# A change to a kernel

A Trainium2 kernel in raw Bass. Each change is traced through the code before it is run; then its result is given, and at the end why.

## The inputs

From the reference program:

~~~python
kernel_name = 'mk_decoder_preln_d2_seqx_r4_66f58d'
~~~

The reference program's inputs, by name, type and shape:

~~~text
x: float32 [8, 512, 256]
ctx_1024: float32 [8, 512, 256]
mask_BxS2_bf1: bool [8, 512]
L0_attn_q_w: float32 [256, 256]
L0_attn_q_b: float32 [256]
L0_attn_k_w: float32 [256, 256]
L0_attn_k_b: float32 [256]
L0_attn_v_w: float32 [256, 256]
L0_attn_v_b: float32 [256]
L0_attn_pk_w: float32 [256, 256]
L0_attn_pk_b: float32 [256]
L0_attn_pv_w: float32 [256, 256]
L0_attn_pv_b: float32 [256]
L0_xattn_W_q: float32 [256, 256]
L0_xattn_W_kv: float32 [256, 512]
L0_xattn_W_c: float32 [256, 256]
L0_ffn_w_gate: float32 [1024, 256]
L0_ffn_w_up: float32 [1024, 256]
L0_ffn_w_down: float32 [256, 1024]
L1_attn_W_qkv: float32 [256, 3072]
L1_attn_W_out: float32 [1024, 256]
L1_xattn_Wq: float32 [256, 256]
L1_xattn_bq: float32 [256]
L1_xattn_Wk: float32 [256, 256]
L1_xattn_bk: float32 [256]
L1_xattn_Wv: float32 [256, 256]
L1_xattn_bv: float32 [256]
L1_xattn_Wo: float32 [256, 256]
L1_xattn_bo: float32 [256]
L1_ffn_router_W: float32 [256, 8]
L1_ffn_router_b: float32 [8]
L1_ffn_W1: float32 [8, 256, 1024]
L1_ffn_b1: float32 [8, 1024]
L1_ffn_W2: float32 [8, 1024, 256]
L1_ffn_b2: float32 [8, 256]
~~~

## The kernel

This version passes the check below. Parts that the changes do not touch are left out, as marked.

~~~python
from contextlib import ExitStack
import math
import numpy as np
import concourse.bass as bass
from concourse import mybir
F32 = mybir.dt.float32
BF16 = mybir.dt.bfloat16
F32R = mybir.dt.float32r
I32 = mybir.dt.int32
U32 = mybir.dt.uint32
U8 = mybir.dt.uint8
ALU = mybir.AluOpType
ACT = mybir.ActivationFunctionType
AX = mybir.AxisListType
P = 128
B, T, C = 8, 512, 256
NT = T // P
KC = C // P
NX = B * NT
H = 16
# ... lines 21 to 24 left out
    def __init__(self, sem, per, before=0):
        self.sem, self.per, self.before = sem, per, before
# ... lines 27 to 37 left out
class Space:
    def __init__(self, nc, ctx, name):
        self.nc, self.ctx, self.name, self.sems = nc, ctx, name, []
    def sb(self, name, shape, dt=F32):
        return self.ctx.enter_context(self.nc.sbuf_tensor(f"{self.name}_{name}", shape, dt))
    def ps(self, name, shape, dt=F32):
        return self.ctx.enter_context(self.nc.psum_tensor(f"{self.name}_{name}", shape, dt))
    def sem(self, name):
        self.sems.append(self.ctx.enter_context(self.nc.semaphore(f"{self.name}_{name}")))
        return self.sems[-1]
# ... lines 48 to 57 left out
def spread_attention(nc, name, x_mem, consts, wq_d, wk_d, wv_d, wo_d, ctx_d, rope, mask_d):
    D, R, PAIRS, GROUPS = 16, 2, H // 2, H // 4
# ... lines 60 to 65 left out
    SLOTS, BANKS, PTS = 3, 2, 10
    ident = consts["ident"]
    scale = float(D) ** -0.5
    at = {}
# ... lines 70 to 116 left out
        for part in range(KC):
            start[("qk", 0, n, part)] = t + 0.1 * part
    for m, t in enumerate((-29.2, -28.5)):
        for part in range(2):
# ... lines 121 to 123 left out
    def in_order(kinds, when=lambda st: at[st]):
        return sorted((st for st in at if st[0] in kinds), key=when)
    def counted(steps):
        return {st: n + 1 for n, st in enumerate(steps)}
    def finishing(steps):
        return [st for st in steps if st[0] not in last_part or st[3] == last_part[st[0]]]
    RINGED = ("norm", "qk", "rot", "v", "turn", "back", "out", "mt")
    BY_ACT = ("norm", "qk", "v", "back", "value")
    ACT_DMA = [("stack", 0, 0, 3), ("mdma", 0, 0)]
    pe_steps = in_order(RINGED + ("max", "exact", "value"))
    nth_full = counted(finishing([st for st in pe_steps if st[0] in RINGED]))
# ... lines 135 to 143 left out
    for n, st in enumerate(pe_steps):
        if st[0] in ("max", "exact"):
# ... lines 146 to 154 left out
    for st in pe_steps:
        if st[0] in ("max", "exact"):
# ... lines 157 to 159 left out
    def soon(st, lag):
        return min(at[st] + lag, next_use.get(st, 1e9) - 0.01)
    act_steps = in_order(("exact", "htok", "high", "mt") + BY_ACT)
    act_steps = sorted(act_steps + ACT_DMA, key=lambda st: -28.95 if st[0] == "stack" else at[st])
    act_steps = [st for st in act_steps if st in finishing(act_steps) and (st[0] != "value" or st[3] == NT - 1)]
    dve_kinds = ("rot", "turn", "out", "mt")
    dve_steps = finishing(in_order(("max", "stat") + dve_kinds, lambda st: soon(st, 0.3) if st[0] in dve_kinds else at[st]))
    dve_steps = sorted(dve_steps + [("cosine", 0, 0), ("rope", 0, 0), ("init", 0, 0), ("cast", 0, 0)],
                       key=lambda st: soon(st, 0.3) if st[0] in dve_kinds else at[st])
    nth_act = counted([st for st in act_steps if st[0] in BY_ACT])
    nth_dve = counted([st for st in dve_steps if st[0] in dve_kinds])
# ... lines 171 to 173 left out
    pool_steps = in_order(("root", "rope", "mall"))
# ... lines 175 to 177 left out
    pt_slot, pt_freed, pt_free = {}, {}, [(n, None) for n in range(PTS)]
    for st in pe_steps:
# ... lines 180 to 185 left out
    with ExitStack() as ctx:
        s = Space(nc, ctx, name)
        h_tok = x_mem[:, 0:NT, :]
        hT, cT = s.sb("hT", [P, KC, T]), s.sb("cT", [P, 2, KC, T])
        wq, wk, wv, wo = (s.sb(n, [P, KC, H * D]) for n in ("wq", "wk", "wv", "wo"))
# ... lines 191 to 197 left out
        PT = s.sb("PT", [P, PTS, R, T])
        V = s.sb("V", [P, 2, NT, H, 2 * D])
        Oraw, O, OT = s.sb("Oraw", [P, 2, T]), s.sb("O", [P, NT, C]), s.sb("OT", [P, KC, T])
        rinv = s.sb("rinv", [P, NT, 4])
        stats, mv, rstd, half, eps = s.sb("stats", [P, NT, 6]), s.sb("mv", [P, NT, 2]), s.sb("rstd", [P, NT]), s.sb("half", [P, NT]), s.sb("eps", [P, NT])
# ... lines 203 to 208 left out
        s_early, s_ones, s_mask, s_wv, s_stack_act, s_mrow_act = (s.sem(n) for n in ("early", "ones", "mask", "wv_in", "stack_act", "mrow_act"))
        s_wk, s_wq, s_rot, s_m8, s_lows = (s.sem(n) for n in ("wk_in", "wq_in", "rot_in", "m8_in", "lows_in"))
        s_ctx = [s.sem(f"ctx{n}") for n in range(2)]
        s_stack, s_mrow = [s.sem(f"stack{g}") for g in range(GROUPS)], [s.sem(f"mrow{g}") for g in range(GROUPS)]
        s_full, s_act, s_dve = s.sem("full"), s.sem("by_act"), s.sem("by_dve")
        s_guarded, s_maxed, s_scored, s_exped, s_valued = (s.sem(n) for n in ("guarded", "maxed", "scored", "exped", "valued"))
        s_stat, s_root, s_htok, s_high, s_mhi, s_inv = (s.sem(n) for n in ("stat", "root", "htok", "high", "mhi", "inv"))
        s_rope, s_mall = s.sem("rope"), s.sem("mall")
# ... lines 217 to 232 left out
        def stack_dmas(eng, g, which, r, parts_of, sem):
            qk = g // 2 * 2 + which
# ... lines 235 to 246 left out
        def pe_program(pe):
# ... lines 248 to 263 left out
            for st in pe_steps:
# ... lines 265 to 339 left out
                elif kind == "qk":
                    kc, c = st[3], n // 2
# ... lines 342 to 435 left out
        def dve_program(dve):
            for st in dve_steps:
# ... lines 438 to 484 left out
                elif kind == "rope":
                    row, low = rows[:, n % 2, :], parts[:, n, 1, :]
# ... lines 487 to 508 left out
        def pool_program(pool):
# ... lines 510 to 515 left out
            for st in pool_steps:
# ... lines 517 to 531 left out
                else:
# ... lines 533 to 556 left out
                    pool.wait_ge(s_high, nth_high[("high", b, n)])
# ... lines 558 to 560 left out
                    pool.tensor_tensor(parts[:, n, 1, :], row, parts[:, n, 0, :].bitcast(F32), ALU.subtract).then_inc(s_rope, 1)
        def sp_program(sp):
            sp.dma_start(m8r[:, :], mask_d).then_inc(s_qmask, 16)
            sp.dma_start(wk[:, :, :], wk_d.rearrange("(k p) n -> p k n", p=P)).then_inc(s_wk, 16)
            sp.dma_start(cT[:, 0, :, :], ctx_d[0].rearrange("(k p) t -> p k t", p=P)).then_inc(s_ctx[0], 16)
# ... lines 566 to 569 left out
            sp.dma_start(wo[:, :, :], wo_d.rearrange("(k p) n -> p k n", p=P)).then_inc(s_load, 16)
# ... lines 571 to 577 left out
            for st in sp_steps:
                kind, b, n = st[:3]
                if kind == "ctx":
                    if b == 0:
                        continue
                    if b >= 2:
                        sp.wait_ge(s_full, max(nth_full[("v", b - 2, 1, 1)], nth_full[("qk", b - 2, 3, KC - 1)]))
                    sp.dma_start(cT[:, b % 2, :, :], ctx_d[b].rearrange("(k p) t -> p k t", p=P)).then_inc(s_ctx[b % 2], 16)
                elif kind == "stack":
                    g, (which, r) = n, ((1, 0), (1, 1), (0, 0), (0, 1))[st[3]]
                    if b and st[3] == 0:
                        sp.wait_ge(s_scored, nth_exact[("exact", b - 1, PER_G * g + PER_G - 1)])
                    if (b, g) == (0, 0):
                        for e in range(2):
                            if which and e == 0:
                                sp.wait_ge(s_high, nth_high[("high", b, which)])
# ... lines 594 to 605 left out
                elif kind == "mdma":
                    sp.wait_ge(s_dve, nth_dve[("mt", b, n)])
# ... lines 608 to 625 left out
def window_attention(nc, name, x_mem, consts, wq_d, wk_d, wv_d, wo_d, ctx_d, rope, bias_d):
    D, R, PAIRS, GROUPS = 16, 2, H // 2, H // 4
# ... lines 628 to 634 left out
    SLOTS, BANKS, PTS = 2, 4, 8
    ident, ident_bf = consts["ident"], consts["ident_bf"]
    scale = float(D) ** -0.5
    def unit(u):
        return u // PER_G * 2 + u % 2, u // 2 % 2
# ... lines 640 to 645 stand in the diff
        for i in range(NT):
            at[("stat", b, i)] = o - 35.4 + i
        at[("root", b, 0)] = o - 31.0
        at[("htok", b, 0)] = o - 29.0
        at[("norm", b, 0)] = o - 25.3
        at[("norm", b, 1)] = o - 23.2
        for n, t in zip(QK_ORDER, (-24.0, -20.0, -16.0, -12.0)):
            for part in range(KC):
                at[("qk", b, n, part)] = o + t + part + 0.5
            at[("rot", b, n)] = o + t + 2.5
# ... lines 656 to 661 stand in the diff
            at[("mt", b, g)] = o + PER_G * g - 3.8
            at[("mdma", b, g)] = o + PER_G * g - 3.0
# ... lines 664 to 666 left out
        for u in range(UNITS):
            at[("cover_exact", b, u)] = o + u
            at[("cover_max", b, u)] = o + u - LEAD + 0.02
            at[("exact", b, u)] = o + u + 0.04
            at[("max", b, u)] = o + u - LEAD + 0.06
        for m, t in enumerate((-13.0, -9.0)):
            for part in range(2):
                at[("v", b, m, part)] = o + t + 0.4 + 0.3 * part
        for c, t in enumerate((18.7, 26.7)):
            at[("back", b, c)] = o + t
        for m, t in enumerate((27.4, 31.4)):
            for part in range(2):
                at[("out", b, m, part)] = o + t + 0.3 * part
    start = {("root", 0, 0): -31.5, ("htok", 0, 0): -31.1, ("root", 1, 0): -31.0, ("htok", 1, 0): -28.3,
             ("init", 0, 0): -31.4, ("cosine", 0, 0): -29.65,
             ("rot", 0, 1): -29.5, ("rope", 0, 1): -29.6, ("high", 0, 1): -29.15,
             ("rot", 0, 0): -29.4, ("rope", 0, 0): -29.0, ("high", 0, 0): -29.0,
             ("rot", 0, 3): -28.2, ("rope", 0, 3): -28.0, ("high", 0, 3): -27.8,
             ("rot", 0, 2): -27.7, ("rope", 0, 2): -27.5, ("high", 0, 2): -26.5, ("cast", 0, 0): -28.9, ("bias", 0, 0): 2.0}
    for c in range(KC):
        start[("norm", 0, c)] = -30.9 + 0.1 * c
    for i in range(NT):
        start[("stat", 0, i)] = -40.0 + i
        start[("stat", 1, i)] = -31.2 + 0.05 * i
    for n, t in ((1, -30.0), (0, -29.8), (3, -28.8), (2, -28.0)):
        for part in range(KC):
            start[("qk", 0, n, part)] = t + 0.1 * part
    for m, t in enumerate((-29.2, -28.5)):
        for part in range(2):
            start[("v", 0, m, part)] = t + 0.1 * part
    at.update(start)
    last_part = {"qk": KC - 1, "v": 1, "out": 1}
    def in_order(kinds, when=lambda st: at[st]):
        return sorted((st for st in at if st[0] in kinds), key=when)
    def counted(steps):
        return {st: n + 1 for n, st in enumerate(steps)}
    def finishing(steps):
        return [st for st in steps if st[0] not in last_part or st[3] == last_part[st[0]]]
    RINGED = ("norm", "qk", "rot", "v", "turn", "back", "out", "mt", "fix")
    BY_ACT = ("norm", "qk", "v", "back", "value")
    ACT_DMA = [("stack", 0, 0, 3), ("mdma", 0, 0)]
    COVERS = ("cover_max", "cover_exact")
    pe_steps = in_order(RINGED + COVERS + ("max", "exact", "value"))
    nth_full = counted(finishing([st for st in pe_steps if st[0] in RINGED]))
    nth_max = counted([st for st in pe_steps if st[0] == "max"])
    nth_exact = counted([st for st in pe_steps if st[0] == "exact"])
    nth_value = counted([st for st in pe_steps if st[0] == "value"])
# ... lines 714 to 719 left out
    for n, st in enumerate(pe_steps):
        if st[0] in COVERS + ("max", "exact"):
            continue
        if first_part(st) == st:
            free = [k for k in range(BANKS) if holder[k] is None or done_part(holder[k]) in set(pe_steps[:n])]
            k = min(free, key=lambda k: used[k])
# ... lines 726 to 730 left out
    for st in pe_steps:
        if st[0] in COVERS:
            st = (st[0][6:],) + st[1:]
            slot[st] = len(seen) % SLOTS
            reused[st] = seen[-SLOTS] if len(seen) >= SLOTS else None
# ... lines 736 to 754 stand in the diff
    pt_slot, pt_freed, pt_free = {}, {}, [(n, None) for n in range(PTS)]
    for st in pe_steps:
        if st[0] == "exact":
            pt_slot[st], pt_freed[st] = pt_free.pop(0)
        elif st[0] == "value":
            _, b, g, k = st
            if k % 2:
                for p in range(2):
                    pt_free.append((pt_slot[("exact", b, PER_G * g + k // 2 * 2 + p)], st))
# ... lines 764 to 771 stand in the diff
        qs, ks = s.sb("qs", [P, PAIRS, T], F32R), s.sb("ks", [P, PAIRS, T], F32R)
        ones = s.sb("ones", [2, T], F32R)
        nmax = s.sb("nmax", [P, 2, 4, 2 * NT])
        mhi, mrow, lows = s.sb("mhi", [64, P], F32R), s.sb("mrow", [64, 2, P], F32R), s.sb("lows", [64, 1])
# ... lines 776 to 787 stand in the diff
        s_load, s_set, s_pad, s_ones, s_init = s.sem("load"), s.sem("set"), s.sem("pad"), s.sem("ones"), s.sem("init")
# ... lines 789 to 800 stand in the diff
            if (b, n) == (0, 0):
                eng.wait_ge(s_early, ROPE - short)
            else:
                eng.wait_ge(s_rope, ROPE * nth_rope[("rope", b, n)] - short)
# ... lines 805 to 813 left out
        def stack_dmas(eng, g, which, r, parts_of, sem):
            qk = g // 2 * 2 + which
            stack = (qs, ks)[which]
            pair = slice(2 * g, 2 * g + 2)
            from_ = slice(64 * (g % 2) + 32 * r, 64 * (g % 2) + 32 * r + 32)
            for j, e in enumerate((0, 0, 1) if which else (0, 1, 0)):
                if e not in parts_of:
                    continue
                eng.dma_start(stack[64 * r + j * D:64 * r + (j + 1) * D, pair, :].bitcast(F32), parts[from_, qk, e, :].bitcast(F32)).then_inc(sem, 16)
# ... lines 823 to 826 left out
                                  mrow[32 * e + 8 * r:32 * e + 8 * r + 8, g % 2, :].bitcast(F32)).then_inc(sem, 16)
        def pe_program(pe):
# ... lines 829 to 835 stand in the diff
                return W[:, bank[st], :]
            def free_slot(st):
# ... lines 838 to 844 left out
            for st in pe_steps:
                kind, b, n = st[:3]
                if kind in COVERS:
# ... lines 848 to 851 left out
                    for r in range(R):
                        rows_r = slice(HALF * r, HALF * r + HALF)
# ... lines 854 to 856 left out
                elif kind == "max":
# ... lines 858 to 862 left out
                    for i in range(2):
                        q0 = (2 * t + i) * P
                        k0 = max(q0 - P, 0)
                        for r in range(R):
                            rows_r = slice(HALF * r, HALF * r + QROWS)
# ... lines 868 to 870 left out
                elif kind == "exact":
# ... lines 872 to 900 left out
                elif kind == "value":
# ... lines 902 to 905 left out
                    if g == 0 and k % 2 == 0:
                        pe.wait_ge(s_act, nth_act[("v", b, k // 2, 1)])
                    pe.wait_ge(s_exped, nth_exact[("exact", b, PER_G * g + k // 2 * 2 + 1)])
                    q0, qn = k * P, min(2 * P, T - k * P)
                    from_ = 2 * P * (k % 2) + 2 * P - qn
                    for j in range(4):
                        p, r = j // 2, j % 2
                        m = pe.matmul(dst[32 * j:32 * j + 32, q0:q0 + qn], V[:, b % 2, k, 4 * g + j, :],
                                      PT[:, pt_slot[("exact", b, PER_G * g + k // 2 * 2 + p)], r, from_:from_ + qn],
                                      start=(k == 0), stop=(k == NT - 1), skip_group_check=True)
                    m.then_inc(s_valued, 1)
                elif kind == "turn":
                    dst = free_bank(st)
                    pe.wait_ge(s_act, nth_act[("value", b, n, NT - 1)])
# ... lines 920 to 922 left out
                elif kind == "back":
                    dst = free_bank(st)
                    pe.wait_ge(s_dve, nth_dve[("turn", b, 2 * n + 1)])
                    for i in range(NT):
                        m = pe.transpose(dst[:, i * P:(i + 1) * P], O[:, i, n * P:(n + 1) * P], ident)
                    m.then_inc(s_full, 1)
                elif kind == "out":
# ... lines 930 to 932 left out
                    if i == 0:
                        if b == 0:
                            pe.wait_ge(s_load, 16)
                        pe.wait_ge(s_act, nth_act[("back", b, KC - 1)])
                    for c in range(KC):
                        m = pe.matmul(dst[:, part * C:(part + 1) * C], OT[:, c, i * P:(i + 1) * P], wo[:, c, :],
# ... lines 939 to 945 left out
                        m = pe.transpose(dst[:, i * P:(i + 1) * P], h_tok[:, i, n * P:(n + 1) * P], ident)
                    m.then_inc(s_full, 1)
# ... lines 948 to 964 stand in the diff
                    dst = free_bank(st)
                    pe.wait_ge(s_act, nth_act[("qk", b, n, KC - 1)])
# ... lines 967 to 969 left out
                elif kind == "v":
                    part = st[3]
                    if b == 0:
# ... lines 973 to 987 stand in the diff
                if kind == "exact":
                    act.wait_ge(s_scored, nth_exact[st])
                    if pt_freed[st]:
# ... lines 991 to 996 stand in the diff
                    before = ("turn", b, n - 2) if n >= 2 else ("turn", b - 1, n + 2)
                    if before in nth_full:
                        act.wait_ge(s_full, nth_full[before])
                    act.copy(Oraw[:, n % 2, :], src).then_inc(s_act, 1)
                elif kind == "mt":
                    act.wait_ge(s_full, nth_full[st])
                    if nth_mhi[st] > 1:
                        act.wait_ge(s_dve, nth_dve[("mt", b, n - 1) if n else ("mt", b - 1, GROUPS - 1)])
                    act.copy(mhi[:, :], src[0:64, 0:P]).then_inc(s_mhi, 1)
                elif kind == "htok":
                    act.wait_ge(s_root, 4 * (b + 1))
                    if b:
                        act.wait_ge(s_full, nth_full[("norm", b - 1, KC - 1)])
                    for i in range(NT):
                        act.activation(h_tok[:, i, :], x_mem[:, NT + b * NT + i, :], ACT.Identity, bias=shift[:, i:i + 1],
                                       scale=rstd[:, i:i + 1]).then_inc(s_htok, 1)
                elif kind == "norm":
# ... lines 1014 to 1020 stand in the diff
                    if before in at:
                        roped(act, *before[1:])
# ... lines 1023 to 1027 left out
                    act.activation(rows[:, n % 2, :], src, ACT.Identity, bias=bqk[:, KC + c:KC + c + 1] if n % 2 else bqs[:, c:c + 1],
                                   scale=1.0 if n % 2 else scale).then_inc(s_act, 1)
                elif kind == "high":
# ... lines 1031 to 1034 left out
                    act.copy(parts[:, n, 0, :], rows[:, n % 2, :]).then_inc(s_high, 1)
                elif kind == "v":
                    act.wait_ge(s_full, nth_full[st])
                    if b >= 2:
                        act.wait_ge(s_valued, nth_value[("value", b - 2, GROUPS - 1, 2 * n + 1)])
                    act.copy(V[:, b % 2, 2 * n:2 * n + 2, :, 0:D], src.rearrange("p (i h d) -> p i h d", i=2, d=D)).then_inc(s_act, 1)
                elif kind == "stack":
                    act.wait_ge(s_high, nth_high[("high", b, 0)])
                    for r in range(R):
                        stack_dmas(act, 0, 0, r, (0,), s_stack_act)
                elif kind == "mdma":
                    act.wait_ge(s_dve, nth_dve[("mt", b, n)])
                    maxima_dmas(act, n, s_mrow_act)
                elif kind == "back":
                    act.wait_ge(s_full, nth_full[st])
                    if b:
                        act.wait_ge(s_full, nth_full[("out", b - 1, 1, 1)])
                    act.copy(OT[:, n, :], src).then_inc(s_act, 1)
        def dve_program(dve):
            for st in dve_steps:
                kind, b, n = st[:3]
                src = W[:, bank[first_part(st)], :] if first_part(st) in bank else None
                if kind == "max":
                    g = n // PER_G
                    before = ("mt", b, g - 2) if g >= 2 else ("mt", b - 1, g + 2)
                    if n % PER_G == 0 and before in nth_full:
                        dve.wait_ge(s_full, nth_full[before])
# ... lines 1062 to 1068 left out
                elif kind == "wide":
                    dve.wait_ge(s_bqk, 16)
                    dve.tensor_copy(bvs[:, :, :], bqk[:, 2 * KC:3 * KC].unsqueeze(2).to_broadcast([P, KC, P])).then_inc(s_wide, 1)
                elif kind == "fix":
# ... lines 1073 to 1078 stand in the diff
                    dve.bn_stats(stats[:, n, :], x_mem[:, NT + b * NT + n, :]).then_inc(s_stat, 1)
                    if n == NT - 1:
                        dve.wait_ge(s_stat, 2 * NT * b + NT)
# ... lines 1082 to 1089 left out
                elif kind == "mt":
# ... lines 1091 to 1096 left out
                    dve.scalar_tensor_tensor(out=mrow[:, n % 2, :], in0=mhi[:, :].bitcast(F32), scalar=lows[:, 0:1], in1=src[0:64, 0:P],
                                             op0=ALU.mult, op1=ALU.add).then_inc(s_dve, 1)
                elif kind == "rot":
                    if b == 0:
                        dve.wait_ge(s_rot, 48)
                    dve.wait_ge(s_full, nth_full[st])
                    before = ("rope", b, n - 2) if n >= 2 else ("rope", b - 1, n + 2)
                    if before in at:
                        roped(dve, *before[1:])
                    dve.tensor_tensor(rsin[:, n % 2, :], src, sin[:, :], ALU.mult).then_inc(s_dve, 1)
                elif kind == "cosine":
                    dve.wait_ge(s_rot, 48)
                    dve.wait_ge(s_act, nth_act[("qk", b, n, KC - 1)])
                    dve.tensor_tensor(parts[:, n, 1, :].bitcast(F32), rows[:, n % 2, :], cos[:, :], ALU.mult).then_inc(s_early, 1)
                elif kind == "rope":
                    row, low = rows[:, n % 2, :], parts[:, n, 1, :]
                    dve.wait_ge(s_early, 1)
                    dve.wait_ge(s_dve, nth_dve[("rot", b, n)])
                    dve.tensor_tensor(row, low.bitcast(F32), rsin[:, n % 2, :], ALU.add).then_inc(s_early, 1)
                    dve.wait_ge(s_early, 2)
                    dve.wait_ge(s_high, nth_high[("high", b, n)])
                    dve.wait_ge(s_early, ROPE - 1)
                    dve.tensor_tensor(low, row, parts[:, n, 0, :].bitcast(F32), ALU.subtract).then_inc(s_early, 1)
                elif kind == "turn":
                    dve.wait_ge(s_full, nth_full[st])
                    if b:
                        dve.wait_ge(s_full, nth_full[("back", b - 1, n // 2)])
                    if nth_turn[st] > 1:
                        dve.wait_ge(s_dve, nth_dve[("turn", b, n - 1) if n else ("turn", b - 1, GROUPS - 1)])
# ... lines 1126 to 1128 left out
                    dve.tensor_tensor(O[:, :, n * 4 * D:(n + 1) * 4 * D].rearrange("p i (j d) -> p i j d", d=D), src4[:, :, :, 0:D],
                                      rinv[:, :, :].unsqueeze(3).to_broadcast([P, NT, 4, D]), ALU.mult).then_inc(s_dve, 1)
                elif kind == "out":
                    dve.wait_ge(s_full, nth_full[st])
                    dve.wait_ge(s_bias, b + 1)
                    xt = x_mem[:, NT + b * NT + 2 * n:NT + b * NT + 2 * n + 2, :]
                    dve.tensor_tensor(xt, src.rearrange("p (i c) -> p i c", c=C), xt, ALU.add).then_inc(s_dve, 1)
        def pool_program(pool):
            for t, value in ((eps, EPS), (half, -0.5), (minus, -1.0)):
# ... lines 1138 to 1142 left out
            for st in pool_steps:
                kind, b, n = st[:3]
                if kind == "root":
# ... lines 1146 to 1149 left out
                    pool.wait_ge(s_root, 4 * b + 1)
                    pool.tensor_tensor(rstd[:, :], rstd[:, :], half[:, :], ALU.pow).then_inc(s_root, 1)
                    pool.wait_ge(s_root, 4 * b + 2)
# ... lines 1153 to 1158 stand in the diff
                    xt = x_mem[:, NT + b * NT:NT + (b + 1) * NT, :]
                    pool.tensor_tensor(xt, xt, bo[:, :].unsqueeze(1).to_broadcast([P, NT, C]), ALU.add).then_inc(s_bias, 1)
                else:
# ... lines 1162 to 1164 left out
                    pool.wait_ge(s_act, nth_act[("qk", b, n, KC - 1)])
                    if (b, n) == (0, 1):
                        turned = parts[:, n, 1, :].bitcast(F32)
                    else:
                        turned = row
                        pool.wait_ge(s_dve, nth_dve[("rot", b, n)])
                    pool.tensor_tensor(turned, row, cos[:, :], ALU.mult).then_inc(s_rope, 1)
                    pool.wait_ge(s_rope, base + 1)
                    if (b, n) == (0, 1):
                        pool.wait_ge(s_dve, nth_dve[("rot", b, n)])
                    pool.tensor_tensor(row, turned, rsin[:, n % 2, :], ALU.add).then_inc(s_rope, 1)
                    pool.wait_ge(s_rope, base + 2)
                    pool.wait_ge(s_high, nth_high[("high", b, n)])
                    if b:
                        for g in (n // 2 * 2, n // 2 * 2 + 1):
# ... lines 1180 to 1187 stand in the diff
            sp.dma_start(band32, consts["window_band"]).then_inc(s_band, 16)
            sp.dma_start(lows[:, :], consts["lows_d"]).then_inc(s_lows, 16)
            sp.dma_start(bo[:, :], bias_d[1].unsqueeze(0).partition_broadcast(P)).then_inc(s_bo, 16)
            sp.dma_start(wo[:, :, :], wo_d.rearrange("(k p) n -> p k n", p=P)).then_inc(s_load, 16)
# ... lines 1192 to 1195 left out
            for st in sp_steps:
                kind, b, n = st[:3]
                if kind == "ctx":
# ... lines 1199 to 1206 stand in the diff
                        sp.wait_ge(s_scored, nth_exact[("exact", b - 1, PER_G * g + PER_G - 1)])
                    if (b, g) == (0, 0):
                        for e in range(2):
                            if which and e == 0:
                                sp.wait_ge(s_high, nth_high[("high", b, which)])
# ... lines 1212 to 1219 left out
                elif kind == "mdma":
                    sp.wait_ge(s_dve, nth_dve[("mt", b, n)])
# ... lines 1222 to 1239 left out
class SelfBuffers:
    def __init__(self, s):
        self.high = [s.sb(n, [P, KC, H * 64], F32R) for n in ("wq", "wk", "wv")]
        self.low = [s.sb(n, [P, KC, H * 64], F32R) for n in ("wq_lo", "wk_lo", "wv_lo")]
        self.wo = s.sb("wo", [P, H * 64 // P, C])
        self.hT_hi, self.hT_lo = s.sb("hT_hi", [P, KC, T], F32R), s.sb("hT_lo", [P, KC, T], F32R)
        self.nmax, self.ones_r, self.ones = s.sb("nmax", [P, NT, P]), s.sb("ones_r", [P, P], F32R), s.sb("ones", [P, 64])
        self.half, self.eps, self.minus = (s.sb(n, [P, NT]) for n in ("half", "eps", "minus"))
def self_attention(nc, x_mem, consts, buffers):
    D = 64
# ... lines 1250 to 1297 left out
    RINGED = ("q", "k", "v", "norm", "mt", "sum", "out")
    def drained_by(kind):
        return "act" if kind in ("v", "mt") else "dve"
    counted = {"ring": lambda kind: kind in RINGED,
# ... lines 1302 to 1304 left out
    for kind in ("exact", "max", "av", "sum"):
        counted[kind] = lambda k, kind=kind: k == kind
# ... lines 1307 to 1319 left out
    BANKS = 3
    with ExitStack() as ctx:
        s = Space(nc, ctx, "self1")
        h_tok = x_mem[:, 0:NT, :]
        (wq, wk, wv), (wq_lo, wk_lo, wv_lo), wo = buffers.high, buffers.low, buffers.wo
        hT_hi, hT_lo, nmax, ones_r, ones = buffers.hT_hi, buffers.hT_lo, buffers.nmax, buffers.ones_r, buffers.ones
        half, eps, minus = buffers.half, buffers.eps, buffers.minus
# ... lines 1327 to 1329 left out
        PT = s.sb("PT", [P, NT, 2, T])
        U = s.sb("U", [P, 2, 2, T])
        Oraw, rcp = s.sb("Oraw", [P, 2, T]), s.sb("rcp", [P, T])
        OT = s.sb("OT", [P, NC, T])
# ... lines 1334 to 1581 left out
    def __init__(self, s, tensor, banks, steps, drained_by, before=None, start=(), banks_of=None):
        self.tensor, self.banks, self.steps = tensor, banks, steps
        self.before = before or self
# ... lines 1585 to 1589 left out
        for st, e in zip(steps, self.who):
# ... lines 1591 to 1615 left out
    def wait_full(self, eng, it, st, iterations=0):
        self.full.wait(eng, it, self.place[st] + 1 + iterations * self.full.per)
    def wait_drained(self, eng, it, st, iterations=0):
# ... lines 1619 to 1621 left out
BAND = LOOKBACK + P
GONE = -3e38
def band_attention(nc, x_mem, consts, a):
# ... lines 1625 to 1641 left out
    with ExitStack() as ctx:
# ... lines 1643 to 1647 left out
        hT_hi, hT_lo = s.sb("hT_hi", [P, KC, T], F32R), s.sb("hT_lo", [P, KC, T], F32R)
        b3, b3s, bvv = s.sb("b3", [P, 3 * KC]), s.sb("b3s", [P, KC]), s.sb("bvv", [P, 2 * C])
        table = s.sb("table", [P, 4 * BAND + 2 * P + 1])
        h_tok, hT = s.sb("h_tok", [P, NT, C]), s.sb("hT", [P, KC, T])
# ... lines 1652 to 1654 left out
        bias = table[:, 0:2 * BAND].rearrange("p (n k) -> p n k", n=2)
# ... lines 1656 to 1662 left out
        E = s.sb("E", [P, NT, BAND])
# ... lines 1664 to 1667 left out
        half, eps = s.sb("half", [P, NT]), s.sb("eps", [P, NT])
# ... lines 1669 to 1680 left out
        s_stat = Loop(s.sem("stat"), 2 * NT, 2 * NT)
# ... lines 1682 to 1736 left out
        def tensor_steps(pe, b, order, ring):
            for kind, n in order:
                if kind == "proj":
                    if n == 0:
                        ring.wait_drained(pe, b, ("norm", KC - 1), -1)
                    dst, cols = ring.free_bank(pe, b, (kind, n)), slice(n * P, (n + 1) * P)
# ... lines 1743 to 1754 left out
                elif kind == "v":
                    dst, cols = ring.free_bank(pe, b, (kind, n)), slice(n * P, (n + 1) * P)
# ... lines 1757 to 1965 left out
INNER = 1024
FC = INNER // P
def ternary_ffn(nc, x_mem, consts, a, following):
    ident = consts["ident"]
    KEEP = 4
    with ExitStack() as ctx:
# ... lines 1972 to 1974 left out
        wq = {n: s.sb("wq_" + n, [P, 2 * INNER], BF16) for n in names}
        part, mean, winv = s.sb("part", [P, 3]), s.sb("mean", [P, 3]), s.sb("winv", [P, 3])
        ones, magic, minus = s.sb("ones", [P, P]), s.sb("magic", [P, 1]), s.sb("minus", [P, 1])
        half, eps = s.sb("half", [P, NT]), s.sb("eps", [P, NT])
# ... lines 1979 to 1991 left out
        D, X = s.ps("D", [P, 512]), s.ps("X", [P, 512])
# ... lines 1993 to 1997 left out
        s_stat, s_root, s_h0, s_h, s_sx, s_fgu = (s.sem(n) for n in ("stat", "root", "h0", "h", "sx", "fgu"))
# ... lines 1999 to 2003 left out
        s_raw, s_wo, s_high, s_low, s_fset = s.sem("raw"), s.sem("wo"), s.sem("high"), s.sem("low"), s.sem("following_set")
        s_nturned, s_nhigh, s_nlow = s.sem("next_turned"), s.sem("next_high"), s.sem("next_low")
        raw = sized[:, :].rearrange("p (k n) -> p k n", k=KC)
# ... lines 2007 to 2012 left out
        with nc.Block() as block:
# ... lines 2014 to 2170 left out
            def _(dve):
# ... lines 2172 to 2177 left out
                def stat(n, tiles):
# ... lines 2179 to 2281 left out
            def _(pool):
                def root(n):
# ... lines 2284 to 2305 left out
                def split(n, k):
                    high, low = following.high[n], following.low[n]
# ... lines 2308 to 2345 left out
SLOTS = NX + EXPERTS - 1
# ... lines 2347 to 2364 left out
        at = NT * XROW
# ... lines 2366 to 2406 left out
def route(s, x_rows, consts, a, m):
    ident, sorted_rows = consts["ident"], consts["sorted_rows"]
    E, G = EXPERTS, len(GROUPS)
    MOST, N_SLOTS = max(t1 - t0 for t0, t1 in GROUPS), SLOTS + AHEAD
    stats, mv = s.sb("stats", [P, NX, 6]), s.sb("mv", [P, NX, 2])
    half, eps, minus = s.sb("half", [P, MOST]), s.sb("eps", [P, MOST]), s.sb("minus", [P, MOST])
    h, hT = m.route_h, m.route_hT
# ... lines 2414 to 2424 left out
    offset, limit, step_, wide = s.sb("offset", [P, E]), s.sb("limit", [P, E]), s.sb("step", [P, E]), s.sb("wide", [P, E, E])
# ... lines 2426 to 2447 left out
    def pool_program(pool):
        def root(g):
# ... lines 2450 to 2475 left out
    def dve_program(dve):
# ... lines 2477 to 2481 left out
        def stat(g):
# ... lines 2483 to 2609 left out
    def act_program(act):
# ... lines 2611 to 2619 left out
        def copy(m):
            act.wait_ge(s_turned, m + 1)
            if m >= 2:
                act.wait_ge(s_logit, 2 * m - 2)
            act.copy(hT[:, m % 2, :], TR[:, m % 2, :]).then_inc(s_copied, 1)
# ... lines 2625 to 2646 left out
def experts(s, consts, a, out, m):
# ... lines 2648 to 2655 left out
    s_turned, s_moved, s_first, s_act, s_dve, s_second, s_y = (s.sem(n) for n in ("turned_x", "moved", "first", "by_act", "by_dve", "second", "y"))
# ... lines 2657 to 2889 left out
def rotation_tables():
    D = C // H
# ... lines 2892 to 2899 left out
    half = D // 2
# ... lines 2901 to 2908 left out
def spread_order():
    D = C // H
# ... lines 2911 to 2986 left out
~~~

## The check

Each version is built for the chip and then run in the instruction-level simulator with its race detector on. The run must end, and the outputs must be finite and agree with the reference within bounds. A version can fail by a data race, a semaphore race, a deadlock, NaN or inf, wrong values, a read of memory that it has not written, or a refusal by the build. The simulator fills memory that was never written with NaN and refuses most reads of bytes that still belong to an earlier tile.

## Change 1, to the kernel above

~~~diff
--- before.py
+++ after.py
@@ -640,6 +640,8 @@
     at = {}
     at[("wide", 0, 0)] = -7.5
     at[("fix", 0, 0)] = -2.5
+    at[("w_hi", 0, 0)] = -20.0
+    at[("w_lo", 0, 0)] = -19.5
     for b in range(B):
         o = UNITS * b
         at[("ctx", b, 0)] = o - 36.0
@@ -656,6 +658,9 @@
             at[("rope", b, n)] = o + t + 3.0
             at[("high", b, n)] = o + t + 5.0
         at[("bias", b, 0)] = o - 8.0
+        if b:
+            at[("ctx_hi", b, 0)] = o - 32.0
+            at[("ctx_lo", b, 0)] = o - 31.6
         for g in range(GROUPS):
             for s4 in range(4):
                 at[("stack", b, g, s4)] = o + PER_G * g - 12.7 + 0.6 * s4
@@ -736,19 +741,20 @@
             seen.append(st)
     def soon(st, lag):
         return min(at[st] + lag, next_use.get(st, 1e9) - 0.01)
-    act_steps = in_order(("exact", "htok", "high", "mt") + BY_ACT)
+    act_steps = in_order(("exact", "htok", "high", "mt", "ctx_hi", "w_hi") + BY_ACT)
     act_steps = sorted(act_steps + ACT_DMA, key=lambda st: -28.95 if st[0] == "stack" else at[st])
     act_steps = [st for st in act_steps if st in finishing(act_steps) and (st[0] != "value" or st[3] == NT - 1)]
     dve_kinds = ("rot", "turn", "out", "mt", "fix")
-    dve_steps = finishing(in_order(("max", "stat", "wide") + dve_kinds, lambda st: soon(st, 0.3) if st[0] in dve_kinds else at[st]))
+    dve_steps = finishing(in_order(("max", "stat", "wide", "norm") + dve_kinds, lambda st: soon(st, 0.3) if st[0] in dve_kinds else at[st]))
+    dve_steps = [st for st in dve_steps if st[:2] != ("norm", 0)]
     dve_steps = sorted(dve_steps + [("cosine", 0, 0), ("rope", 0, 0), ("init", 0, 0), ("cast", 0, 0)],
-                       key=lambda st: soon(st, 0.3) if st[0] in dve_kinds else at[st])
+                       key=lambda st: soon(st, 0.3) if st[0] in dve_kinds + ("norm",) else at[st])
     nth_act = counted([st for st in act_steps if st[0] in BY_ACT])
-    nth_dve = counted([st for st in dve_steps if st[0] in dve_kinds])
+    nth_dve = counted([st for st in dve_steps if st[0] in dve_kinds + ("norm",)])
     nth_high = counted([st for st in act_steps if st[0] == "high"])
     nth_mhi = counted([st for st in act_steps if st[0] == "mt"])
     nth_turn = counted([st for st in dve_steps if st[0] == "turn"])
-    pool_steps = in_order(("root", "rope", "bias"))
+    pool_steps = in_order(("root", "rope", "bias", "ctx_lo", "w_lo"))
     pool_steps.remove(("rope", 0, 0))
     nth_rope = counted([st for st in pool_steps if st[0] == "rope"])
     sp_steps = [st for st in in_order(("ctx", "stack", "mdma")) if st not in ACT_DMA + [("stack", 0, 0, 1)]]
@@ -764,8 +770,11 @@
     with ExitStack() as ctx:
         s = Space(nc, ctx, name)
         h_tok = x_mem[:, 0:NT, :]
-        hT, cT = s.sb("hT", [P, KC, T]), s.sb("cT", [P, 2, KC, T])
-        wq, wk, wv, wo = (s.sb(n, [P, KC, H * D]) for n in ("wq", "wk", "wv", "wo"))
+        hT_hi, hT_lo, cT_hi, cT_lo = (s.sb(n, sh, F32R) for n, sh in (("hT_hi", [P, KC, T]), ("hT_lo", [P, KC, T]),
+                                                                      ("cT_hi", [P, KC, T]), ("cT_lo", [P, KC, T])))
+        high = [s.sb(n, [P, KC, H * D], F32R) for n in ("wq_hi", "wk_hi", "wv_hi")]
+        low = [s.sb(n, [P, KC, H * D], F32R) for n in ("wq_lo", "wk_lo", "wv_lo")]
+        cT, wo = s.sb("cT", [P, KC, T]), s.sb("wo", [P, KC, H * D])
         cos, sin, turnm = s.sb("cos", [P, T]), s.sb("sin", [P, T]), s.sb("turnm", [P, P])
         rows, rsin = s.sb("rows", [P, 2, T]), s.sb("rsin", [P, 2, T])
         parts = s.sb("parts", [P, NQK, 2, T], F32R)
@@ -776,12 +785,15 @@
         PT = s.sb("PT", [P, PTS, R, T])
         V = s.sb("V", [P, 2, NT, H, 2 * D])
         Oraw, O, OT = s.sb("Oraw", [P, 2, T]), s.sb("O", [P, NT, C]), s.sb("OT", [P, KC, T])
+        hT0 = O[:, :, :].rearrange("p i c -> p (i c)").rearrange("p (k t) -> p k t", k=KC)
         rinv = s.sb("rinv", [P, NT, 4])
         stats, mv, rstd, half, eps = s.sb("stats", [P, NT, 6]), s.sb("mv", [P, NT, 2]), s.sb("rstd", [P, NT]), s.sb("half", [P, NT]), s.sb("eps", [P, NT])
         minus, shift = s.sb("minus", [P, NT]), s.sb("shift", [P, NT])
         bqk, bqs = s.sb("bqk", [P, 3 * KC]), s.sb("bqs", [P, KC])
         bvs, bo = s.sb("bvs", [P, KC, P]), s.sb("bo", [P, C])
         band = s.sb("band", [P, 2, 4, 2 * P], BF16)
+        raw = PT[:, PTS - 2:PTS, :, :].rearrange("p s r t -> p (s r t)")
+        wq, wk, wv = (raw[:, n * KC * C:(n + 1) * KC * C].rearrange("p (k n) -> p k n", k=KC) for n in range(3))
         band32 = PT[:, 0:2, :, :].rearrange("p h r (i c) -> p h (r i) c", i=2)
         S = s.ps("S", [P, SLOTS, R, 512])
         W = s.ps("W", [P, BANKS, 512])
@@ -789,12 +801,12 @@
         s_early, s_wv, s_stack_act, s_mrow_act = (s.sem(n) for n in ("early", "wv_in", "stack_act", "mrow_act"))
         s_wk, s_wq, s_rot, s_lows, s_bqk, s_bo = (s.sem(n) for n in ("wk_in", "wq_in", "rot_in", "lows_in", "bqk_in", "bo_in"))
         s_band, s_cast, s_bqs, s_wide, s_bias = s.sem("band_in"), s.sem("cast"), s.sem("bqs"), s.sem("wide"), s.sem("bias")
-        s_ctx = [s.sem(f"ctx{n}") for n in range(2)]
+        s_ctx = s.sem("ctx")
         s_stack, s_mrow = [s.sem(f"stack{g}") for g in range(GROUPS)], [s.sem(f"mrow{g}") for g in range(GROUPS)]
         s_full, s_act, s_dve = s.sem("full"), s.sem("by_act"), s.sem("by_dve")
         s_guarded, s_maxed, s_scored, s_exped, s_valued = (s.sem(n) for n in ("guarded", "maxed", "scored", "exped", "valued"))
         s_stat, s_root, s_htok, s_high, s_mhi, s_inv = (s.sem(n) for n in ("stat", "root", "htok", "high", "mhi", "inv"))
-        s_rope = s.sem("rope")
+        s_rope, s_ctx_hi, s_ctx_lo, s_w_hi, s_w_lo = (s.sem(n) for n in ("rope", "ctx_hi", "ctx_lo", "w_hi", "w_lo"))
         NDMA, FEWER = 12 * 16, 0
         ROPE = 3
         def roped(eng, b, n, short=0):
@@ -829,7 +841,7 @@
             def free_bank(st):
                 before = emptied[st]
                 if before:
-                    if before[0] in BY_ACT:
+                    if before[0] in BY_ACT and before not in nth_dve:
                         pe.wait_ge(s_act, nth_act[before])
                     else:
                         pe.wait_ge(s_dve, nth_dve[before])
@@ -948,17 +960,30 @@
                 elif kind == "qk":
                     kc, c = st[3], n // 2
                     dst = free_bank(st) if kc == 0 else W[:, bank[first_part(st)], :]
-                    if n % 2:
-                        if b == 0:
+                    cols = slice(c * P, (c + 1) * P)
+                    if b == 0:
+                        if n % 2:
                             pe.wait_ge(s_wk, 16)
-                        pe.wait_ge(s_ctx[b % 2], 16 * (b // 2 + 1))
-                        w, src = wk, cT[:, b % 2, kc, :]
+                            pe.wait_ge(s_ctx, 16)
+                            w, src = wk, cT[:, kc, :]
+                        else:
+                            pe.wait_ge(s_wq, 16)
+                            pe.wait_ge(s_act, nth_act[("norm", b, KC - 1)])
+                            w, src = wq, hT0[:, kc, :]
+                        m = pe.matmul(dst, w[:, kc, cols], src, start=(kc == 0), stop=(kc == KC - 1))
                     else:
-                        if b == 0:
-                            pe.wait_ge(s_wq, 16)
-                        pe.wait_ge(s_act, nth_act[("norm", b, KC - 1)])
-                        w, src = wq, hT[:, kc, :]
-                    m = pe.matmul(dst, w[:, kc, c * P:(c + 1) * P], src, start=(kc == 0), stop=(kc == KC - 1))
+                        if b == 1:
+                            pe.wait_ge(s_w_lo, 3)
+                        if n % 2:
+                            pe.wait_ge(s_ctx_lo, b)
+                            hi, lo = cT_hi[:, kc, :], cT_lo[:, kc, :]
+                        else:
+                            pe.wait_ge(s_dve, nth_dve[("norm", b, KC - 1)])
+                            hi, lo = hT_hi[:, kc, :], hT_lo[:, kc, :]
+                        w_hi, w_lo = high[n % 2][:, kc, cols], low[n % 2][:, kc, cols]
+                        pe.matmul(dst, w_hi, hi, start=(kc == 0), stop=False)
+                        pe.matmul(dst, w_hi, lo, start=False, stop=False)
+                        m = pe.matmul(dst, w_lo, hi, start=False, stop=(kc == KC - 1))
                     if kc == KC - 1:
                         m.then_inc(s_full, 1)
                 elif kind == "rot":
@@ -973,15 +998,22 @@
                         pe.wait_ge(s_wv, 16)
                     dst = free_bank(st) if part == 0 else W[:, bank[first_part(st)], :]
                     i = 2 * n + part
+                    if b:
+                        pe.wait_ge(s_ctx_lo, b)
                     for kc in range(KC):
-                        m = pe.matmul(dst[:, part * C:(part + 1) * C], cT[:, b % 2, kc, i * P:(i + 1) * P], wv[:, kc, :],
-                                      start=(kc == 0), stop=(kc == KC - 1))
+                        half, rows_i = dst[:, part * C:(part + 1) * C], slice(i * P, (i + 1) * P)
+                        if b == 0:
+                            m = pe.matmul(half, cT[:, kc, rows_i], wv[:, kc, :], start=(kc == 0), stop=(kc == KC - 1))
+                        else:
+                            pe.matmul(half, cT_hi[:, kc, rows_i], high[2][:, kc, :], start=(kc == 0), stop=False)
+                            pe.matmul(half, cT_hi[:, kc, rows_i], low[2][:, kc, :], start=False, stop=False)
+                            m = pe.matmul(half, cT_lo[:, kc, rows_i], high[2][:, kc, :], start=False, stop=(kc == KC - 1))
                     if part == 1:
                         m.then_inc(s_full, 1)
         act_qk = [st for st in act_steps if st[0] == "qk"]
         def act_program(act):
-            act.dma_start(wq[:, :, :], wq_d.rearrange("(k p) n -> p k n", p=P)).then_inc(s_wq, 16)
-            act.dma_start(wv[:, :, :], wv_d.rearrange("(k p) n -> p k n", p=P)).then_inc(s_wv, 16)
+            act.dma_start(wq, wq_d.rearrange("(k p) n -> p k n", p=P)).then_inc(s_wq, 16)
+            act.dma_start(wv, wv_d.rearrange("(k p) n -> p k n", p=P)).then_inc(s_wv, 16)
             for st in act_steps:
                 kind, b, n = st[:3]
                 src = W[:, bank[first_part(st)], :] if first_part(st) in bank else None
@@ -991,6 +1023,8 @@
                         act.wait_ge(s_valued, nth_value[pt_freed[st]])
                     else:
                         act.wait_ge(s_cast, 1)
+                        if pt_slot[st] >= PTS - 2:
+                            act.wait_ge(s_w_lo, 3)
                     act.activation(PT[:, pt_slot[st], :, :], S[:, slot[st], :, :], ACT.Exp).then_inc(s_exped, 1)
                 elif kind == "value":
                     act.wait_ge(s_valued, nth_value[st])
@@ -1014,7 +1048,15 @@
                     act.wait_ge(s_full, nth_full[st])
                     if b:
                         act.wait_ge(s_full, nth_full[("qk", b - 1, 2, KC - 1)])
-                    act.copy(hT[:, n, :], src).then_inc(s_act, 1)
+                    act.copy((hT_hi if b else hT0)[:, n, :], src).then_inc(s_act, 1)
+                elif kind == "ctx_hi":
+                    act.wait_ge(s_ctx, 16 * (b + 1))
+                    act.wait_ge(s_full, max(nth_full[("v", b - 1, 1, 1)], nth_full[("qk", b - 1, 3, KC - 1)]))
+                    act.copy(cT_hi[:, :, :], cT[:, :, :]).then_inc(s_ctx_hi, 1)
+                elif kind == "w_hi":
+                    act.wait_ge(s_full, max(nth_full[("v", 0, 1, 1)], nth_full[("qk", 0, 2, KC - 1)]))
+                    for t, of in zip(high, (wq, wk, wv)):
+                        act.copy(t[:, :, :], of).then_inc(s_w_hi, 1)
                 elif kind == "qk":
                     act.wait_ge(s_full, nth_full[st])
                     before = ("rope", b, n - 2) if n >= 2 else ("rope", b - 1, n + 2)
@@ -1073,6 +1115,9 @@
                     dve.wait_ge(s_full, nth_full[st])
                     dve.wait_ge(s_bo, 16)
                     dve.tensor_tensor(bo[:, :], src[:, 0:C], bo[:, :], ALU.add).then_inc(s_dve, 1)
+                elif kind == "norm":
+                    dve.wait_ge(s_act, nth_act[st])
+                    dve.tensor_tensor(hT_lo[:, n, :], src, hT_hi[:, n, :].bitcast(F32), ALU.subtract).then_inc(s_dve, 1)
                 elif kind == "stat":
                     if b and n == 0:
                         dve.wait_ge(s_root, 4 * b)
@@ -1153,6 +1198,13 @@
                     pool.tensor_tensor(shift[:, :], mv[:, :, 0], rstd[:, :], ALU.mult).then_inc(s_root, 1)
                     pool.wait_ge(s_root, 4 * b + 3)
                     pool.tensor_tensor(shift[:, :], shift[:, :], minus[:, :], ALU.mult).then_inc(s_root, 1)
+                elif kind == "ctx_lo":
+                    pool.wait_ge(s_ctx_hi, b)
+                    pool.tensor_tensor(cT_lo[:, :, :], cT[:, :, :], cT_hi[:, :, :].bitcast(F32), ALU.subtract).then_inc(s_ctx_lo, 1)
+                elif kind == "w_lo":
+                    pool.wait_ge(s_w_hi, 3)
+                    for t, of, hi in zip(low, (wq, wk, wv), high):
+                        pool.tensor_tensor(t[:, :, :], of, hi[:, :, :].bitcast(F32), ALU.subtract).then_inc(s_w_lo, 1)
                 elif kind == "bias":
                     pool.wait_ge(s_htok, NT * (b + 1))
                     pool.wait_ge(s_dve, nth_dve[("fix", 0, 0)])
@@ -1180,8 +1232,8 @@
                             stacked(pool, b - 1, g)
                     pool.tensor_tensor(parts[:, n, 1, :], row, parts[:, n, 0, :].bitcast(F32), ALU.subtract).then_inc(s_rope, 1)
         def sp_program(sp):
-            sp.dma_start(wk[:, :, :], wk_d.rearrange("(k p) n -> p k n", p=P)).then_inc(s_wk, 16)
-            sp.dma_start(cT[:, 0, :, :], ctx_d[0].rearrange("(k p) t -> p k t", p=P)).then_inc(s_ctx[0], 16)
+            sp.dma_start(wk, wk_d.rearrange("(k p) n -> p k n", p=P)).then_inc(s_wk, 16)
+            sp.dma_start(cT[:, :, :], ctx_d[0].rearrange("(k p) t -> p k t", p=P)).then_inc(s_ctx, 16)
             sp.dma_start(bqk[:, :], bias_d[0]).then_inc(s_bqk, 16)
             for t, d in zip((turnm, sin, cos), rope[::-1]):
                 sp.dma_start(t[:, :], d).then_inc(s_rot, 16)
@@ -1199,8 +1251,10 @@
                     if b == 0:
                         continue
                     if b >= 2:
-                        sp.wait_ge(s_full, max(nth_full[("v", b - 2, 1, 1)], nth_full[("qk", b - 2, 3, KC - 1)]))
-                    sp.dma_start(cT[:, b % 2, :, :], ctx_d[b].rearrange("(k p) t -> p k t", p=P)).then_inc(s_ctx[b % 2], 16)
+                        sp.wait_ge(s_ctx_lo, b - 1)
+                    else:
+                        sp.wait_ge(s_full, max(nth_full[("v", 0, 1, 1)], nth_full[("qk", 0, 3, KC - 1)]))
+                    sp.dma_start(cT[:, :, :], ctx_d[b].rearrange("(k p) t -> p k t", p=P)).then_inc(s_ctx, 16)
                 elif kind == "stack":
                     g, (which, r) = n, ((1, 0), (1, 1), (0, 0), (0, 1))[st[3]]
                     if b and st[3] == 0:
~~~

### Trace

1. The diff, in order.
 - New steps: w_hi at -20, w_lo at -19.5; for b >= 1, ctx_hi at `o - 32.0` and ctx_lo at `o - 31.6`.
 - The ACT list gains ctx_hi and w_hi, the DVE list gains norm for b >= 1, the Pool list gains ctx_lo and w_lo; nth_dve now counts norm.
 - Buffers: hT becomes hT_hi/hT_lo; cT drops to one buffer plus cT_hi/cT_lo; the weights become high/low; hT0 views O; raw wq/wk/wv view PT slots 6 and 7.
 - Semaphores: a single s_ctx, and new s_ctx_hi, s_ctx_lo, s_w_hi, s_w_lo.
 - free_bank sends norm of b >= 1 to s_dve.
 - PE qk and v use three F32R products for b >= 1.
 - The first exps into slots 6 and 7 wait for s_w_lo 3.
 - ACT gains the ctx_hi and w_hi code, and its norm copy now writes hT_hi or hT0; DVE gains norm; Pool gains ctx_lo and w_lo; for b >= 2 SP reloads cT after s_ctx_lo.

2. Do the raw weights fit their alias? Two PT slots hold 2*2*512 = 2048 fp32 per partition; the weights need 3*2*256 = 1536. band32 lies in slots 0 and 1, so they are disjoint. pt_free starts 0..7 and pops from the front, so slots 6 and 7 are first taken with pt_freed None, and that branch waits `s_w_lo, 3`. Pool reads the raw weights until that count. The alias is closed.

3. Is hT0 over O safe? ACT norm(0) writes it, PE reads it in qk(0,0) and qk(0,2), and DVE writes O first in turn(0,0). That turn waits for nth_full of the turn, which PE signals after those qk steps in its in-order matmul stream. The PSUM page of the Trainium skill says that MATMULs start and complete in program order. Closed.

4. Does norm for b >= 1 race? ACT copies the bank to hT_hi and increments s_act. DVE waits for `nth_act[st]`, then reads the same bank and hT_hi. free_bank then waits for the DVE count, so PE cannot refill early. hT_lo is overwritten only after ACT norm, which waited for qk(b-1,2). DVE has one PSUM and one SBUF input, which is legal. Bank reads by ACT and DVE are ordered.

5. Are the weight splits ready? w_hi waits for v(0,1,1), at -28.4, and qk(0,2,1), at -27.9; ACT sits at -20. Pool waits for three w_hi increments. PE for b = 1 waits `s_w_lo, 3` before qk(1), which starts at 16-24+0.5 = -7.5. The writes are to F32R tiles, and the raw operands are only read by then. This order is fine.

6. The context chain needs UNITS. `unit(u)` gives pair `u // PER_G * 2 + u % 2` and half `u // 2 % 2`: two pairs times two halves, so PER_G = 4, which agrees with `PER_G * g + k // 2 * 2 + p` for k in 0..3. PAIRS = 8 gives UNITS = 16. The schedule agrees: stack(b,g) at o+4g-12.7 waits for exact(b-1,4g+3) at o-16+4g+3+0.04 = o+4g-12.96, just earlier. Likewise norm(b) at o-25.3 waits for a qk of b-1 no later than o-16-12+1.5 = o-26.5.

7. First trip, b = 1, o = 16: SP ctx waits for v(0,1,1) and qk(0,3,1), at -28.4 and -28.7. The load brings s_ctx to 32. ACT ctx_hi(1), at -16, waits `16 * (b + 1)` = 32 and the same PE steps. All are early in PE order. Pool ctx_lo(1) waits for s_ctx_hi 1. Nothing circular.

8. Second trip, b = 2, o = 32. SP waits `s_ctx_lo, 1`, met, and s_ctx reaches 48. ACT ctx_hi(2) sits at 32-32 = 0.0, just before exact(0,0) at 0.04. Its wait is `max(nth_full[("v", b - 1, 1, 1)], nth_full[("qk", b - 1, 3, KC - 1)])`. For b-1 = 1, v(1,1,1) sits on PE at 16-9+0.4+0.3 = 7.7. So ACT at 0.0 waits for a PE step at 7.7.

9. Can PE reach 7.7 with ACT parked at 0.0? The third qk of batch 1, which has t = -16, has parts at 0.5 and 1.5. ACT drains it at 1.5, after ctx_hi(2). PE rot for that n, at 16-16+2.5 = 2.5, runs `pe.wait_ge(s_act, nth_act[("qk", b, n, KC - 1)])`. That s_act value needs ACT to pass ctx_hi(2), so PE never leaves 2.5 or an earlier point. v(1,1,1) comes later in PE order, and s_full cannot reach the required count, because only PE raises it.

10. Could another reader free it, or could ACT run past? The ACT queue is strict FIFO in the Trainium skill's TensorE page, and the wait stands in the same program as the later steps. The keys place ctx_hi by `at`; only the stack step has an override, and `start` holds no ctx_hi entry. No DMA or Pool step increments s_full. A second knot is the exps: the score slots number two, shared by max and exact, and ACT's exps all come after 0.0. The cycle is ACT ctx_hi(2) -> PE v(1,1,1) -> PE rot(1,n) -> ACT qk(1,n) -> behind ctx_hi(2).

11. A middle trip, b = 4, o = 64, has the same shape: ctx_hi at 32, v(3,1,1) at 48-8.3 = 39.7. The last, b = 7: ctx_hi at 80, v(6,1,1) at 87.7. Only b = 1 escapes, since `start` moved batch 0's steps to about -28.

12. Remaining places. The cT reload is ordered: Pool ctx_lo(b-1) follows ACT ctx_hi(b-1), and both readers are done at `s_ctx_lo, b - 1`. cT_lo for b is rewritten only after ACT's wait on the PE readers of b-1. Each s_ctx load is fully landed before the next is issued, so the multiples of 16 do not mix. Space grows by (16+12+4+2) - (4+8+8) = 14 KiB per partition, and the total cannot be formed from the printed lines.

13. Weighing: the data orders close and the splits are sound. The wait of ctx_hi(2) on a PE step 7.7 units later is circular on every schedule, because each engine's order is fixed. The forecast is a hang in the first layer with this attention, before any output can be compared; a space refusal remains a small, unseen possibility.

Verdict before the run: it deadlocks (chance of passing: 4 in 100).

### Result

The version deadlocked.

~~~text
DeadlockException: Deadlock detected!
simulate(): machine quiescent with 41 timeline(s) still parked — deadlock:
  core 0 I-14265: parked on SemWait { wait: SyncWait { sync_type: semaphore, id: 120, ant_name: Some("cross1_exped"), wait_mode: sem_ge_imm, wait_value: Some(1), wait_reg: None }, receive_overhead_ns: 29 }
  core 0 I-1
~~~

## Trying a fix

Steps 8 to 10 found it. The printed entry of the message, cut after that, waits for `cross1_exped` 1: no exp ran, because ctx_hi(2) at 0.0 precedes exact(0,0) at 0.04. A repair must place ctx_hi after v(b-1,1,1) at o-24.3 without trapping ctx_lo on Pool.

~~~diff
--- before.py
+++ after.py
@@ -660,6 +660,6 @@
         at[("bias", b, 0)] = o - 8.0
         if b:
-            at[("ctx_hi", b, 0)] = o - 32.0
-            at[("ctx_lo", b, 0)] = o - 31.6
+            at[("ctx_hi", b, 0)] = o - 24.1
+            at[("ctx_lo", b, 0)] = o - 25.1
         for g in range(GROUPS):
             for s4 in range(4):
~~~

ACT now reaches ctx_hi after v(b-1,1,1) at o-24.3 and before the first qk at o-23.5. Pool takes ctx_lo before the rope at o-25, which waits for high at o-23; behind that rope, ctx_lo would hold qk, then norm(b,1) and high, in a new cycle. SP still reloads later, at o-36 against o-41.1 for the previous ctx_lo. No space or counts change. Left-out waits and races hidden by the hang remain a smaller risk. Chance of passing: 84 in 100.

The patched version passed the check.

The run confirms that the hang is gone and shows no further fault. It cures the fault, since `ctx_hi` now follows its PE producers. The moves of both keys were run together, so neither is proven alone. The forecast's cycle behind the rope assumes that the first `qk` is odd; `QK_ORDER` is left out. The try's "must" is too strict: `ctx_hi` may also stand ahead of o-24.3, so long as PE needs nothing that stands behind it on ACT to finish v(b-1,1,1). The patched version was not run on a chip.

## Why change 1 failed

The rule comes from the code: each engine runs its steps in the order of their sorted keys, and a wait holds everything behind it in that stream. So a step's place must let its producers finish without anything that stands behind it. Only PE raises `s_full`.

The same rule sets where `ctx_lo` can stand on Pool. Left at `o - 31.6`, it would for b >= 2 park ahead of `root` at `o - 31.0`. `htok` at `o - 29.0` needs that root, and it stands ahead of the moved `ctx_hi` on ACT. Pool would then wait for ACT and ACT for Pool.

The same in-order streams would hang a chip (not run). The earlier kernel had no such ACT step; the context-reuse wait stood on SP alone.

The trace in hindsight. The forecast of the trace was right. Step 8 decided it, and steps 9 and 10 close the circle. Step 9 led with `rot` at 2.5 and left room for "an earlier point"; the message fits step 10's second knot, the exps behind 0.0, which is likely where PE parked. Step 10's slot reuse rests partly on left-out lines. The patched version keeps the splits, the raw-weight alias and the single cT, so its pass supports steps 2 to 5 and 12 in the simulator. It also settles the open space total, since the repair changes no buffer.

To carry over. When a time-keyed schedule gains a step on an in-order engine, compare its key with the keys of every step it waits for at b = 1, 2 and a middle batch, and check what its own wait holds up behind it. Start-up overrides can hide the circle for the first batch.
